# A change to a kernel

A Trainium2 kernel in raw Bass. Each change is traced through the code before it is run; then its result is given, and at the end why.

## The inputs

From the reference program:

~~~python
kernel_name = 'mk_dlrm_tower_d1_rec_r8_5dce54'
~~~

The reference program's inputs, by name, type and shape:

~~~text
dense_ctx: float32 [2048, 16]
ids: int32 [2048, 32]
tbl_0: float32 [1250, 256]
tbl_1: float32 [1000, 256]
tbl_2: float32 [1000, 256]
tbl_3: float32 [1000, 256]
tbl_4: float32 [12500, 256]
tbl_5: float32 [1250, 256]
tbl_6: float32 [1250, 256]
tbl_7: float32 [1000, 256]
tbl_8: float32 [12500, 256]
tbl_9: float32 [1000, 256]
tbl_10: float32 [1250, 256]
tbl_11: float32 [1000, 256]
tbl_12: float32 [12500, 256]
tbl_13: float32 [1000, 256]
tbl_14: float32 [1000, 256]
tbl_15: float32 [1000, 256]
tbl_16: float32 [12500, 256]
tbl_17: float32 [12500, 256]
tbl_18: float32 [1250, 256]
tbl_19: float32 [1000, 256]
tbl_20: float32 [1000, 256]
tbl_21: float32 [1000, 256]
tbl_22: float32 [12500, 256]
tbl_23: float32 [1250, 256]
tbl_24: float32 [1250, 256]
tbl_25: float32 [1000, 256]
tbl_26: float32 [1000, 256]
tbl_27: float32 [12500, 256]
tbl_28: float32 [1000, 256]
tbl_29: float32 [12500, 256]
tbl_30: float32 [1000, 256]
tbl_31: float32 [1000, 256]
W_top1: float32 [512, 512]
b_top1: float32 [512]
W_top2: float32 [512, 256]
b_top2: float32 [256]
W_top3: float32 [256, 1]
~~~

## The kernel

This version passes the check below. Lines that stand in the diff are not repeated here, as marked.

~~~python
import concourse.bass as bass
from concourse import mybir
from concourse.alu_op_type import AluOpType as ALU
from contextlib import ExitStack
F32 = mybir.dt.float32
F32R = mybir.dt.float32r
I32 = mybir.dt.int32
U32 = mybir.dt.uint32
ACT = mybir.ActivationFunctionType
P = 128
B = 2048
N = 32
D = 256
C = 16
H1 = 512
H2 = 256
PAIRS = N * (N - 1) // 2
FEAT = PAIRS + C
PAIR_AT = [r * (2 * N - r - 1) // 2 for r in range(N)]
KD = D // P
# ... lines 21 to 72 stand in the diff
        w2_sb = sb("w2_sb", [P, K1, H2])
        b2_sb = sb("b2_sb", [P, K2])
# ... lines 75 to 106 stand in the diff
        sel_done = sem("sel_done")
# ... lines 108 to 139 stand in the diff
            sp.dma_start(w2_sb[:, :, :], w2.rearrange("(k p) n -> p k n", p=P)).then_inc(consts_in, 16)
# ... lines 141 to 149 stand in the diff
                for par in range(2):
                    for c in range(BANKS):
                        pool.wait_ge(staged, r * (2 * BANKS) + (par * BANKS + c + 1))
                        pool.sem_inc(slots_taken, 1)
                        for t in range(4 * c, 4 * c + BANK[c]):
                            nc.gpsimd.indirect_dma_start(
                                out=rows[:, par, t, :], out_offset=None, in_=table,
                                in_offset=bass.IndirectOffsetOnAxis(ap=row_at[:, par, t:t + 1], axis=0),
                            ).then_inc(landed[par * BANKS + c], 16)
        @block.tensor
        def _(pe):
            def turn(par, c, rnd, n):
# ... lines 162 to 251 stand in the diff
                            select(n, d)
# ... lines 253 to 486 stand in the diff
        "w3": np.ascontiguousarray(np.asarray(W_top3).reshape(K2, P).T),
    }
    nc = bacc.Bacc("TRN2", target_bir_lowering=False, num_devices=1)
    args = [nc.dram_tensor(n, a.shape, mybir.dt.from_np(a.dtype), kind="ExternalInput").ap()
            for n, a in arrays.items()]
    y = nc.dram_tensor("y", (1, B), F32, kind="ExternalOutput").ap()
    dlrm_tower(nc, *args, y)
    result = run_bass_kernel_spmd(nc, [arrays], core_ids=[0])
    return result.results[0]["y"].reshape(B, 1)
~~~

## The check

Each version is built for the chip and then run in the instruction-level simulator with its race detector on. The run must end, and the outputs must be finite and agree with the reference within bounds. A version can fail by a data race, a semaphore race, a deadlock, NaN or inf, wrong values, a read of memory that it has not written, or a refusal by the build. The simulator fills memory that was never written with NaN and refuses most reads of bytes that still belong to an earlier tile.

## Change 1, to the kernel above

~~~diff
--- before.py
+++ after.py
@@ -21,52 +21,85 @@
 KF = FEAT // P
 K1 = H1 // P
 K2 = H2 // P
-NM = 2
+SELECTED = (26, 28, 30, 31)
+NM = len(SELECTED)
 NG = N - NM
+ORDER = [f for f in range(N) if f not in SELECTED] + list(SELECTED)
 VM = 1000
 KV = -(-VM // P)
 V_LAST = VM - (KV - 1) * P
-STEP = 64
+STEP = 32
 FPG = P // STEP
 TILES = NG // FPG
 STEPS = B // STEP
-BANKS = 4
-BANK = [4, 4, 4, TILES - 12]
-BLOCKS = STEP * N // P
-BPQ = 4
+BANK = [4, TILES - 4]
+BANKS = len(BANK)
 SPB = P // N
+BPU = STEP // SPB // BANKS
 GROUP = 512
 GROUPS = B // GROUP
 SPG = GROUP // STEP
 BPG = GROUP // SPB
 UPG = SPG * BANKS
-PPG = 2 * NM
+LOT = 256
+LOTS = B // LOT
+UPL = UPG * LOT // GROUP
 HOTS = KV // 2
+PIECES = NM * 2
 WHOLE, EARLY, LATE = (0, BPG), (0, 96), (96, 32)
-A0 = {"t1": 0, "t2": 4, "l1": 6, "l2": 8, "l3": 9, "all": 10}
-A1 = {"t1": 0, "t2": 4, "l1": 6, "l2": 8, "all": 9}
-BETWEEN = -1
-DENSE_PLAN = ([("t1", n, BETWEEN) for n in range(8)] + [("t2", k, 1 + k) for k in range(4)]
-              + [("l1", m, u) for m, u in enumerate((7, 9, 13, 15))]
-              + [("l2", 0, 18), ("l2", 1, 20), ("l3", 0, 22)])
-EARLY_PLAN = ([("t1", n, 24 + n // 3) for n in range(8)] + [("t2", k, 27 + k // 2) for k in range(4)]
-              + [("l1", m, u) for m, u in enumerate((29, 29, 30, 30))]
-              + [("l2", 0, 31), ("l2", 1, 31), ("l3", 0, 31)])
-SELECT_AT = [2 + 5 * p // 2 for p in range(PPG * (GROUPS - 1))]
+FILL = {"t1": 0, "t2": 8, "l1": 12, "l2": 16, "l3": 19}
+FILLS = (9, 10)
+INSIDE = 100
+DENSE_PLAN = ([("t1", n, INSIDE) for n in range(8)] + [("pair", n, n) for n in range(8)]
+              + [("t2", k, 8 + k) for k in range(4)] + [("l1", m, 12 + 2 * m) for m in range(4)]
+              + [("l2", 0, 20), ("l2", 1, 21), ("l3", 0, 23)])
+EARLY_PLAN = ([("t1", n, INSIDE + 24) for n in range(8)] + [("pair", n, 24 + n // 4) for n in range(8)]
+              + [("t2", k, 26 + k // 2) for k in range(4)]
+              + [("l1", m, 28 + m // 2) for m in range(4)]
+              + [("l2", 0, 30), ("l2", 1, 30), ("l3", 0, 31)])
+SELECT_AT = [1, 3, 5, 7, 9, 11, 13, 14]
+PAIRED = [8 - max(r for r in range(N) if PAIR_AT[r] <= (KF - 1 - n) * P) // 4 for n in range(KF)]
+def plan_of(g):
+    last = isinstance(g, int) and g == GROUPS - 1
+    pieces = []
+    if not isinstance(g, int) or g > 0:
+        pieces += [(k, n, u, g - 1, WHOLE) for k, n, u in DENSE_PLAN]
+    if last:
+        pieces += [(k, n, u, g, EARLY) for k, n, u in EARLY_PLAN]
+    for half in range(1 if last else 2):
+        lot = g * 2 + half + 1
+        for p, at in enumerate(SELECT_AT):
+            pieces.append(("sel", p, half * UPL + at, lot, half))
+            for c in range(HOTS):
+                unit = SELECT_AT[p - 1] if p and c < HOTS // 2 else at - 1
+                pieces.append(("hot", p * HOTS + c, half * UPL + unit, lot, half))
+    plan = {}
+    for kind, n, unit, d, part in sorted(pieces, key=lambda x: x[0] == "hot"):
+        plan.setdefault(unit, []).append((kind, n, d, part))
+    return plan
+def late_plan():
+    steps = [(k, n) for n in range(8) for k in ("t1", "pair")]
+    return steps + [(k, n) for k, n, _ in DENSE_PLAN if k not in ("t1", "pair")]
+def units_until(d, part):
+    if part is WHOLE:
+        return d * UPG + UPG
+    return (GROUPS - 1) * UPG + (part[0] + part[1]) // BPU
+def emptied(wait, done, d, fill):
+    wait(done[fill % 2], d * FILLS[fill % 2] + (fill // 2 + 1))
 def dlrm_tower(nc, table, ids, base, ident, tab_m, ids_m, chunk_row, ctx_rows, w1, b1, w2, b2, w3, y):
     stack = ExitStack()
     with stack:
         def sb(name, shape, dt=F32):
             return stack.enter_context(nc.sbuf_tensor(name, shape, dt))
-        def ps(name):
-            return stack.enter_context(nc.psum_tensor(name, [P, 512], F32))
+        def ps(name, cols=512):
+            return stack.enter_context(nc.psum_tensor(name, [P, cols], F32))
         def sem(name):
             return stack.enter_context(nc.semaphore(name))
         ids_sb = sb("ids_sb", [P, STEPS * TILES], I32)
         base_sb = sb("base_sb", [P, TILES])
         ident_sb = sb("ident_sb", [P, P])
         chunk_row_sb = sb("chunk_row_sb", [P, KV])
-        ids_m_sb = sb("ids_m_sb", [P, NM, B], I32)
+        ids_m_sb = sb("ids_m_sb", [P, 2, NM, LOT], I32)
         ctx_sb = sb("ctx_sb", [P, GROUPS, SPB, C])
         w1_sb = sb("w1_sb", [P, KF, H1])
         b1_sb = sb("b1_sb", [P, K1])
@@ -75,32 +108,38 @@
         w3_sb = sb("w3_sb", [P, K2])
         row_at = sb("row_at", [P, 2, TILES], U32)
         rows = sb("rows", [P, 2, TILES, D])
-        rows_t = sb("rows_t", [P, 2, KD, STEP * N])
+        rows_t = sb("rows_t", [P, 2, 2, KD, STEP * N], F32R)
         tab_hi = sb("tab_hi", [P, NM, KV, D], F32R)
         tab_lo = sb("tab_lo", [P, NM, KV, D], F32R)
-        hot = sb("hot", [P, HOTS, GROUP], F32R)
-        sel_t = sb("sel_t", [P, GROUPS, KD, NM, GROUP])
+        hot = sb("hot", [P, HOTS, LOT], F32R)
+        sel_t = sb("sel_t", [P, 2, KD, NM, LOT])
         gram = sb("gram", [P, N, BPG])
-        tab_raw = gram[:, :, :].rearrange("p a b -> p (a b)").rearrange(
-            "p (f c d) -> p f c d", f=NM, c=KV)
+        turned_m = sb("turned_m", [P, SPB, N, N])
+        flat = turned_m[:, :, :, :].rearrange("p s j i -> p (s j i)")
+        h1 = flat[:, 0:K1 * GROUP].rearrange("p (k n) -> p k n", k=K1)
+        h2 = flat[:, K1 * GROUP:(K1 + K2) * GROUP].rearrange("p (k n) -> p k n", k=K2)
+        tab_raw = [t.rearrange("p (f c d) -> p f c d", f=2, c=KV)
+                   for t in (gram[:, :, :].rearrange("p a b -> p (a b)"), flat)]
         feat = sb("feat", [P, SPB, FEAT])
-        h1 = feat
         feat_t = sb("feat_t", [P, KF, GROUP])
-        h2 = feat_t
-        y_sb = sb("y_sb", [1, B])
+        y_sb = sb("y_sb", [1, GROUP])
         turn_ps = [ps(f"turn_ps{k}") for k in range(KD)]
-        gram_ps = [ps(f"gram_ps{i}") for i in range(2)]
-        dense_ps = [ps(f"dense_ps{i}") for i in range(2)]
-        sel_ps = [ps(f"sel_ps{k}") for k in range(KD)]
+        gram_ps = [ps(f"gram_ps{i}", 1024) for i in range(2)]
+        four_ps = [gram_ps[i][:, j * 512:(j + 1) * 512] for i in range(2) for j in range(2)]
+        dense_ps = ps("dense_ps")
+        sel_ps = ps("sel_ps")[:, :].rearrange("p (k s) -> p k s", k=KD)
         ids_in, ids_rest_in, ident_in = sem("ids_in"), sem("ids_rest_in"), sem("ident_in")
         tab_in = [sem(f"tab_in{f}") for f in range(NM)]
-        ids_m_in, consts_in = sem("ids_m_in"), sem("consts_in")
+        chunk_row_in, consts_in = sem("chunk_row_in"), sem("consts_in")
+        ids_m_in = [sem(f"ids_m_in{i}") for i in range(2)]
         staged = sem("staged")
         slots_taken = sem("slots_taken")
         landed = [sem(f"landed{i}") for i in range(2 * BANKS)]
         turned = [sem(f"turned{k}") for k in range(KD)]
-        kept = [sem(f"kept{k}") for k in range(KD)]
-        gram_done = sem("gram_done")
+        kept_hi = [sem(f"kept_hi{k}") for k in range(KD)]
+        kept_lo = [sem(f"kept_lo{k}") for k in range(KD)]
+        first_hi, first_lo = sem("first_hi"), sem("first_lo")
+        multiplied = sem("multiplied")
         gram_kept = sem("gram_kept")
         split_hi, split_lo = sem("split_hi"), sem("split_lo")
         hot_done = sem("hot_done")
@@ -108,32 +147,27 @@
         sel_kept = sem("sel_kept")
         full = [sem(f"full{i}") for i in range(2)]
         done = [sem(f"done{i}") for i in range(2)]
-        act_went_on = sem("act_went_on")
+        paired = sem("paired")
         stored = sem("stored")
-        first_of = [A0, A1]
-        def bank_view(c):
-            f0 = sum(BANK[:c]) * FPG
-            return slice(f0, f0 + BANK[c] * FPG)
         block = stack.enter_context(nc.Block())
         @block.sync
         def _(sp):
             early = 2 * TILES
+            def load_ids_m(lot, par):
+                sp.dma_start(ids_m_sb[:, par, :, :],
+                             ids_m[:, bass.ds(lot * LOT, LOT)].partition_broadcast(P)
+                             ).then_inc(ids_m_in[par], 16)
             sp.dma_start(ids_sb[:, 0:early], ids[:, 0:early]).then_inc(ids_in, 16)
-            sp.dma_start(base_sb[:, :], base).then_inc(ids_in, 16)
-            sp.dma_start(ident_sb[:, :], ident).then_inc(ident_in, 16)
             for f in range(NM):
-                sp.dma_start(tab_raw[:, f, 0:KV - 1, :],
+                sp.dma_start(tab_raw[f // 2][:, f % 2, 0:KV - 1, :],
                              tab_m[f, 0:(KV - 1) * P, :].rearrange("(c p) d -> p c d", p=P)
                              ).then_inc(tab_in[f], 16)
-                sp.dma_start(tab_raw[0:V_LAST, f, KV - 1, :], tab_m[f, (KV - 1) * P:VM, :]
+                sp.dma_start(tab_raw[f // 2][0:V_LAST, f % 2, KV - 1, :], tab_m[f, (KV - 1) * P:VM, :]
                              ).then_inc(tab_in[f], 16)
                 if f == 0:
-                    sp.dma_start(chunk_row_sb[:, :], chunk_row).then_inc(ids_m_in, 16)
-                    sp.dma_start(ids_m_sb[:, :, 0:GROUP], ids_m[:, 0:GROUP].partition_broadcast(P)
-                                 ).then_inc(ids_m_in, 16)
+                    load_ids_m(0, 0)
+            load_ids_m(1, 1)
             sp.dma_start(ids_sb[:, early:], ids[:, early:]).then_inc(ids_rest_in, 16)
-            sp.dma_start(ids_m_sb[:, :, GROUP:], ids_m[:, GROUP:].partition_broadcast(P)
-                         ).then_inc(consts_in, 16)
             sp.dma_start(ctx_sb[:, :, :, :],
                          ctx_rows.rearrange("(g t) (s c) -> t g s c", t=BPG, c=C)).then_inc(consts_in, 16)
             sp.dma_start(w1_sb[:, :, :], w1.rearrange("(k p) n -> p k n", p=P)).then_inc(consts_in, 16)
@@ -141,9 +175,10 @@
             sp.dma_start(b1_sb[:, :], b1).then_inc(consts_in, 16)
             sp.dma_start(b2_sb[:, :], b2).then_inc(consts_in, 16)
             sp.dma_start(w3_sb[:, :], w3).then_inc(consts_in, 16)
-            sp.wait_ge(done[0], A0["all"] * (GROUPS + 1))
-            sp.dma_start(y, y_sb[:, :]).then_inc(stored, 16)
-            sp.wait_ge(stored, 16)
+            with sp.Fori(1, GROUPS) as g:
+                for par in range(2):
+                    sp.wait_ge(hot_done, g * (2 * PIECES * HOTS) + (par - 1) * (PIECES * HOTS))
+                    load_ids_m(g * 2 + par, par)
         @block.gpsimd
         def _(pool):
             with pool.Fori(0, STEPS // 2) as r:
@@ -162,90 +197,103 @@
                 pe.wait_ge(landed[par * BANKS + c], rnd * (16 * BANK[c]) + 16 * BANK[c])
                 for k in range(KD):
                     if not isinstance(n, int) or n > 0:
-                        pe.wait_ge(kept[k], n)
+                        pe.wait_ge(kept_lo[k], n)
                     for t in range(BANK[c]):
                         last = nc.tensor.transpose(turn_ps[k][:, t * P:(t + 1) * P],
                                                    rows[:, par, 4 * c + t, k * P:(k + 1) * P],
                                                    ident_sb[:, :])
                     last.then_inc(turned[k], 1)
-            def multiply(par, c, q):
+            def multiply(par, c, n):
                 if c == 0:
                     for k in range(KD):
-                        pe.wait_ge(kept[k], q + BANKS)
-                if not isinstance(q, int) or q >= 2:
-                    pe.wait_ge(gram_kept, q - 1)
-                for b in range(BPQ):
+                        pe.wait_ge(kept_lo[k], n + BANKS)
+                if not isinstance(n, int) or n >= 2:
+                    pe.wait_ge(gram_kept, n - 1)
+                for b in range(BPU):
                     for k in range(KD):
-                        at = (c * BPQ + b) * P
-                        x = rows_t[:, par, k, at:at + P]
-                        last = nc.tensor.matmul(gram_ps[c % 2][:, b * P:(b + 1) * P], x, x,
-                                                start=(k == 0), stop=(k == KD - 1))
-                last.then_inc(gram_done, 1)
-            def select(piece, g):
+                        at = (c * BPU + b) * P
+                        last = nc.tensor.matmul(
+                            gram_ps[c][:, b * 2 * P:(b + 1) * 2 * P].rearrange("p (h x) -> p h x", h=2),
+                            rows_t[:, par, 0, k, at:at + P], rows_t[:, par, :, k, at:at + P],
+                            start=(k == 0), stop=(k == KD - 1))
+                last.then_inc(multiplied, 1)
+            def select(piece, lot):
                 f, half = divmod(piece, 2)
-                pe.wait_ge(hot_done, g * (PPG * HOTS) + (piece + 1) * HOTS)
-                if isinstance(g, int) and g == 0 and half == 0:
+                pe.wait_ge(hot_done, lot * (PIECES * HOTS) + (piece + 1) * HOTS)
+                if isinstance(lot, int) and lot == 0 and half == 0:
                     pe.wait_ge(split_lo, 2 * f + 2)
-                if half == 0 and (f or not isinstance(g, int) or g):
-                    pe.wait_ge(sel_kept, g * NM + f)
+                if half == 0 and (f or not isinstance(lot, int) or lot):
+                    pe.wait_ge(sel_kept, lot * NM + f)
                 for k in range(KD):
                     for c in range(HOTS):
                         v = half * HOTS + c
                         rows_v = V_LAST if v == KV - 1 else P
                         for tab in (tab_hi, tab_lo):
                             last = nc.tensor.matmul(
-                                sel_ps[k][:, :], tab[0:rows_v, f, v, k * P:(k + 1) * P],
-                                hot[0:rows_v, c, :], start=(v == 0 and tab is tab_hi),
-                                stop=(v == KV - 1 and tab is tab_lo))
+                                sel_ps[:, k, :], tab[0:rows_v, f, v, k * P:(k + 1) * P],
+                                hot[0:rows_v, c, :], start=(v == 0 and k == 0 and tab is tab_hi),
+                                stop=(v == KV - 1 and k == KD - 1 and tab is tab_lo))
                 last.then_inc(sel_done, 1)
             def dense(kind, n, d, part):
-                i = n % 2
+                if kind == "pair":
+                    return
+                fill = FILL[kind] + n
+                bank = bank_for(four_ps, dense_ps, fill, part)
                 end = part[0] + part[1]
                 cols = SPB * part[1]
+                if kind == "t1" and n == 0:
+                    pe.wait_ge(gram_kept, units_until(d, part))
+                if fill > FILL["t2"] and part is not LATE:
+                    emptied(pe.wait_ge, done, d, 17 if kind == "l3" else fill - 1)
+                elif fill >= 4 and (kind == "t1" or part is LATE):
+                    emptied(pe.wait_ge, done, d, fill - 4)
+                elif kind == "t2":
+                    for i in range(2):
+                        if not isinstance(d, int) or d > 0:
+                            pe.wait_ge(done[i], d * FILLS[i])
+                elif not isinstance(d, int) or d > 0:
+                    pe.wait_ge(done[fill % 2], d * FILLS[fill % 2])
                 if kind == "t1":
-                    if n == 0:
-                        pe.wait_ge(gram_kept, quads_of(d, part))
-                    if n > 1 or not isinstance(d, int) or d > 0:
-                        pe.wait_ge(done[i], d * first_of[i]["all"] + n // 2)
                     for c in range(4):
-                        j = n * 4 + c
-                        if j < N - 1:
-                            last = nc.tensor.transpose(dense_ps[i][0:end, c * P:(c + 1) * P],
-                                                       gram[:, j, 0:end], ident_sb[:, :])
+                        j = N - 4 * (n + 1) + c
+                        last = nc.tensor.transpose(bank[0:end, c * P:(c + 1) * P],
+                                                   gram[:, j, 0:end], ident_sb[:, :])
                 elif kind == "t2":
-                    for b in range(2):
-                        pe.wait_ge(done[b], d * first_of[b]["all"] + (first_of[b]["t2"] + n // 2))
+                    pe.wait_ge(paired, d * 8 + PAIRED[n])
+                    k = KF - 1 - n
                     for c in range(SPB):
-                        last = nc.tensor.transpose(dense_ps[i][:, c * P:c * P + end],
-                                                   feat[0:end, c, n * P:(n + 1) * P],
+                        last = nc.tensor.transpose(bank[:, c * P:c * P + end],
+                                                   feat[0:end, c, k * P:(k + 1) * P],
                                                    ident_sb[0:end, 0:end])
                 elif kind == "l1":
-                    for b in range(2):
-                        pe.wait_ge(done[b], d * first_of[b]["all"] + (first_of[b]["l1"] + n // 2))
+                    emptied(pe.wait_ge, done, d, 10)
+                    emptied(pe.wait_ge, done, d, 11)
                     for k in range(KF):
-                        last = nc.tensor.matmul(dense_ps[i][:, 0:cols], w1_sb[:, k, n * P:(n + 1) * P],
+                        last = nc.tensor.matmul(bank[:, 0:cols], w1_sb[:, k, n * P:(n + 1) * P],
                                                 feat_t[:, k, 0:cols], start=(k == 0), stop=(k == KF - 1))
                 elif kind == "l2":
-                    for b in range(2):
-                        pe.wait_ge(done[b], d * first_of[b]["all"] + first_of[b]["l2"])
+                    emptied(pe.wait_ge, done, d, 14)
+                    emptied(pe.wait_ge, done, d, 15)
                     for k in range(K1):
-                        last = nc.tensor.matmul(dense_ps[i][:, 0:cols], w2_sb[:, k, n * P:(n + 1) * P],
+                        last = nc.tensor.matmul(bank[:, 0:cols], w2_sb[:, k, n * P:(n + 1) * P],
                                                 h1[:, k, 0:cols], start=(k == 0), stop=(k == K1 - 1))
                 else:
-                    pe.wait_ge(done[0], d * A0["all"] + A0["l3"])
-                    pe.wait_ge(done[1], d * A1["all"] + A1["all"])
+                    emptied(pe.wait_ge, done, d, 16)
+                    emptied(pe.wait_ge, done, d, 17)
                     for k in range(K2):
-                        last = nc.tensor.matmul(dense_ps[0][0:1, 0:cols], w3_sb[:, k:k + 1],
+                        last = nc.tensor.matmul(bank[0:1, 0:cols], w3_sb[:, k:k + 1],
                                                 h2[:, k, 0:cols], start=(k == 0), stop=(k == K2 - 1))
-                last.then_inc(full[i], 1)
+                last.then_inc(full[fill % 2], 1)
             def group(g, plan):
                 for u in range(UPG):
                     i, c = divmod(u, BANKS)
                     if not (isinstance(g, int) and g == GROUPS - 1 and i == SPG - 1):
                         turn((i + 1) % 2, c, g * (SPG // 2) + (i + 1) // 2, g * UPG + (u + BANKS))
-                    if u == 0:
-                        for kind, n, d, part in plan.get(BETWEEN, ()):
-                            dense(kind, n, d, part)
+                    for kind, n, d, part in plan.get(INSIDE + u, ()):
+                        dense(kind, n, d, part)
+                        if n == 7:
+                            emptied(pe.wait_ge, done, d, 6)
+                            emptied(pe.wait_ge, done, d, 7)
                     multiply(i % 2, c, g * UPG + u)
                     for kind, n, d, part in plan.get(u, ()):
                         if kind == "sel":
@@ -253,234 +301,252 @@
                         elif kind != "hot":
                             dense(kind, n, d, part)
             pe.wait_ge(ident_in, 16)
-            for p in range(PPG):
+            for p in range(PIECES):
+                if p == 2:
+                    for c in range(BANKS):
+                        turn(0, c, 0, c)
                 select(p, 0)
-            for c in range(BANKS):
-                turn(0, c, 0, c)
+            pe.wait_ge(first_lo, 1)
             group(0, plan_of(0))
-            pe.wait_ge(consts_in, 16 * 7)
+            pe.wait_ge(consts_in, 16 * 6)
             with pe.Fori(1, GROUPS - 1) as g:
                 group(g, plan_of(g))
             group(GROUPS - 1, plan_of(GROUPS - 1))
-            for kind, n, _ in DENSE_PLAN:
+            for kind, n in late_plan():
                 dense(kind, n, GROUPS, LATE)
         @block.vector
         def _(dve):
-            def keep_turned(par, c, n):
-                dve.wait_ge(turned[1], n + 1)
-                nc.vector.tensor_copy(
-                    rows_t[:, par, 1, :].rearrange("p (s f) -> p f s", f=N)[:, bank_view(c), :],
-                    turn_ps[1][:, 0:BANK[c] * P].rearrange("p (f s) -> p f s", s=STEP)).then_inc(kept[1], 1)
+            def keep_lo(par, c, k):
+                out, src = bank_of(rows_t, turn_ps, par, c, k, 1)
+                hi, _ = bank_of(rows_t, turn_ps, par, c, k, 0)
+                return nc.vector.tensor_tensor(out, src, hi.bitcast(F32), ALU.subtract)
+            def keep_lo_selected(par, i):
+                out, src = selected_of(rows_t, sel_t, par, i, 1)
+                hi, _ = selected_of(rows_t, sel_t, par, i, 0)
+                return nc.vector.tensor_tensor(out, src, hi.bitcast(F32), ALU.subtract)
+            def keep_turned(par, c, n, i, selected=True):
+                for k in range(KD):
+                    dve.wait_ge(kept_hi[k], n + 1)
+                    if k == KD - 1 and c == BANKS - 1 and selected:
+                        keep_lo_selected(par, i)
+                    keep_lo(par, c, k).then_inc(kept_lo[k], 1)
             def stage(par, c, step):
                 nc.vector.tensor_tensor(row_at[:, par, 4 * c:4 * c + BANK[c]],
                                         ids_sb[:, bass.ds(step * TILES + 4 * c, BANK[c])],
                                         base_sb[:, 4 * c:4 * c + BANK[c]], ALU.add).then_inc(staged, 1)
-            def keep_gram(c, q, first_block):
-                dve.wait_ge(gram_done, q + 1)
+            def keep_gram(c, n, first_block):
+                dve.wait_ge(multiplied, n + 1)
                 for s in range(SPB):
-                    own = gram_ps[c % 2][s * N:(s + 1) * N, :].rearrange("p (b x) -> p b x", b=BPQ)
-                    last = nc.vector.tensor_copy(
-                        gram[s * N:(s + 1) * N, :, first_block:first_block + BPQ].rearrange("p j b -> p b j"),
-                        own[:, :, s * N:(s + 1) * N])
+                    own = gram_ps[c][s * N:(s + 1) * N, :].rearrange("p (b h x) -> p b h x", b=BPU, h=2)
+                    last = nc.vector.scalar_tensor_tensor(
+                        out=gram[s * N:(s + 1) * N, :, first_block:first_block + BPU].rearrange(
+                            "p j b -> p b j"),
+                        in0=own[:, :, 0, s * N:(s + 1) * N], scalar=0.5,
+                        in1=own[:, :, 1, s * N:(s + 1) * N], op0=ALU.mult, op1=ALU.add)
                 last.then_inc(gram_kept, 1)
-            def build_hot(chunk, number, g):
+            def build_hot(chunk, lot, par):
                 f, v = divmod(chunk, KV)
                 c = v % HOTS
-                if c == 0 and (not isinstance(number, int) or number > 0):
-                    dve.wait_ge(sel_done, number)
-                nc.vector.tensor_scalar(hot[:, c, :], ids_m_sb[:, f, bass.ds(g * GROUP, GROUP)],
+                if chunk == 0:
+                    dve.wait_ge(ids_m_in[par], (lot - par) * 8 + 16)
+                if c == 0 and (not isinstance(lot, int) or lot or chunk):
+                    dve.wait_ge(sel_done, lot * PIECES + chunk // HOTS)
+                nc.vector.tensor_scalar(hot[:, c, :], ids_m_sb[:, par, f, :],
                                         chunk_row_sb[:, v:v + 1], None, ALU.is_equal).then_inc(hot_done, 1)
             def dense(kind, n, d, part, g):
-                if n % 2:
+                blocks = slice(part[0], part[0] + part[1])
+                if kind == "pair":
+                    if n % 2:
+                        emptied(dve.wait_ge, done, d, n)
+                    for r in range(N - 4 * (n + 1), N - 4 * n):
+                        if r < N - 1:
+                            last = nc.vector.tensor_tensor(
+                                feat[blocks, :, PAIR_AT[r]:PAIR_AT[r] + N - 1 - r],
+                                turned_m[blocks, :, r, r + 1:N], turned_m[blocks, :, r + 1:N, r], ALU.add)
+                    last.then_inc(paired, 1)
                     return
+                fill = FILL[kind] + n
+                if fill % 2:
+                    return
+                bank = bank_for(four_ps, dense_ps, fill, part)
                 cols = SPB * part[1]
-                blocks = slice(part[0], part[0] + part[1])
-                dve.wait_ge(full[0], d * A0["all"] + (A0[kind] + n // 2 + 1))
+                dve.wait_ge(full[0], d * FILLS[0] + (fill // 2 + 1))
                 if kind == "t1":
                     if n == 0:
                         nc.vector.tensor_copy(feat[blocks, :, PAIRS:FEAT], ctx_sb[blocks, g, :, :])
-                    for c in range(4):
-                        r = n * 4 + c
-                        src = dense_ps[0][blocks, c * P:(c + 1) * P].rearrange("p (s i) -> p s i", s=SPB)
-                        last = nc.vector.tensor_copy(feat[blocks, :, PAIR_AT[r]:PAIR_AT[r] + N - 1 - r],
-                                                     src[:, :, r + 1:N])
+                    last = nc.vector.tensor_copy(*columns_of(turned_m, bank, n, blocks))
                 elif kind == "t2":
-                    last = nc.vector.tensor_copy(
-                        feat_t[:, n, 0:cols].rearrange("p (s b) -> p s b", s=SPB),
-                        dense_ps[0][:, :].rearrange("p (s b) -> p s b", s=SPB)[:, :, blocks])
+                    last = nc.vector.tensor_copy(*features_of(feat_t, bank, n, blocks, cols))
                 elif kind == "l1":
-                    last = nc.vector.tensor_scalar(h1[:, n, 0:cols], dense_ps[0][:, 0:cols],
+                    last = nc.vector.tensor_scalar(h1[:, n, 0:cols], bank[:, 0:cols],
                                                    b1_sb[:, n:n + 1], 0.0, ALU.add, ALU.max)
-                elif kind == "l2":
-                    last = nc.vector.tensor_scalar(h2[:, n, 0:cols], dense_ps[0][:, 0:cols],
+                else:
+                    last = nc.vector.tensor_scalar(h2[:, n, 0:cols], bank[:, 0:cols],
                                                    b2_sb[:, n:n + 1], 0.0, ALU.add, ALU.max)
-                else:
-                    last = nc.vector.tensor_copy(
-                        y_sb[0:1, bass.ds(g * GROUP + part[0] * SPB, cols)].rearrange(
-                            "p (b s) -> p s b", s=SPB),
-                        dense_ps[0][0:1, 0:cols].rearrange("p (s b) -> p s b", s=SPB))
                 last.then_inc(done[0], 1)
             def group(g, plan):
+                last_group = isinstance(g, int) and g == GROUPS - 1
                 for u in range(UPG):
                     i, c = divmod(u, BANKS)
-                    last_group = isinstance(g, int) and g == GROUPS - 1
                     if not (last_group and i == SPG - 1):
-                        keep_turned((i + 1) % 2, c, g * UPG + (u + BANKS))
+                        keep_turned((i + 1) % 2, c, g * UPG + (u + BANKS), (i + 1) % SPG)
                     if not (last_group and i + 3 >= SPG):
                         stage((i + 1) % 2, c, g * SPG + (i + 3))
-                    if u == 0:
-                        for kind, n, d, part in plan.get(BETWEEN, ()):
-                            dense(kind, n, d, part, d)
-                    keep_gram(c, g * UPG + u, u * BPQ)
+                    for kind, n, d, part in plan.get(INSIDE + u, ()):
+                        dense(kind, n, d, part, d if part is WHOLE else GROUPS - 1)
+                    keep_gram(c, g * UPG + u, u * BPU)
                     for kind, n, d, part in plan.get(u, ()):
                         if kind == "hot":
-                            build_hot(n, d * PPG + n // HOTS, d)
+                            build_hot(n, d, (part + 1) % 2)
                         elif kind != "sel":
                             dense(kind, n, d, part, d if part is WHOLE else GROUPS - 1)
             dve.wait_ge(ids_in, 32)
             for par in range(2):
                 nc.vector.tensor_tensor(row_at[:, par, :], ids_sb[:, par * TILES:(par + 1) * TILES],
                                         base_sb[:, :], ALU.add).then_inc(staged, BANKS)
-            dve.wait_ge(ids_m_in, 32)
-            for p in range(PPG):
+            dve.wait_ge(chunk_row_in, 16)
+            for p in range(PIECES):
                 f, half = divmod(p, 2)
+                if p == 4:
+                    dve.wait_ge(ids_rest_in, 16)
+                    for c in range(BANKS):
+                        keep_turned(0, c, c, 0, selected=False)
+                        stage(0, c, 2)
                 if half == 0:
-                    for chunks, valid in ((slice(0, KV - 1), P), (slice(KV - 1, KV), V_LAST)):
-                        dve.wait_ge(split_hi, 2 * f + (1 if valid == P else 2))
-                        nc.vector.tensor_tensor(tab_lo[0:valid, f, chunks, :], tab_raw[0:valid, f, chunks, :],
-                                                tab_hi[0:valid, f, chunks, :].bitcast(F32),
-                                                ALU.subtract).then_inc(split_lo, 1)
+                    for v, (chunks, valid) in enumerate(((slice(0, KV - 1), P), (slice(KV - 1, KV), V_LAST))):
+                        dve.wait_ge(split_hi, 2 * f + v + 1)
+                        nc.vector.tensor_tensor(
+                            tab_lo[0:valid, f, chunks, :], tab_raw[f // 2][0:valid, f % 2, chunks, :],
+                            tab_hi[0:valid, f, chunks, :].bitcast(F32), ALU.subtract).then_inc(split_lo, 1)
                 for c in range(HOTS):
-                    build_hot(p * HOTS + c, p, 0)
-            dve.wait_ge(ids_rest_in, 16)
-            for c in range(BANKS):
-                keep_turned(0, c, c)
-                stage(0, c, 2)
-            dve.wait_ge(consts_in, 16 * 7)
+                    build_hot(p * HOTS + c, 0, 0)
+            dve.wait_ge(first_hi, 1)
+            keep_lo_selected(0, 0).then_inc(first_lo, 1)
+            dve.wait_ge(consts_in, 16 * 6)
             group(0, plan_of(0))
             with dve.Fori(1, GROUPS - 1) as g:
                 group(g, plan_of(g))
             group(GROUPS - 1, plan_of(GROUPS - 1))
-            for kind, n, _ in DENSE_PLAN:
+            for kind, n in late_plan():
                 dense(kind, n, GROUPS, LATE, GROUPS - 1)
         @block.scalar
         def _(act):
-            def keep_turned(par, c, n, g, i):
-                act.wait_ge(turned[0], n + 1)
-                last = nc.scalar.copy(
-                    rows_t[:, par, 0, :].rearrange("p (s f) -> p f s", f=N)[:, bank_view(c), :],
-                    turn_ps[0][:, 0:BANK[c] * P].rearrange("p (f s) -> p f s", s=STEP))
-                if c == BANKS - 1:
-                    if i == 0:
-                        act.wait_ge(sel_kept, g * NM + NM)
-                        act.sem_inc(act_went_on, 1)
-                    last = nc.scalar.copy(
-                        rows_t[:, par, :, :].rearrange("p k (s f) -> p k f s", f=N)[:, :, NG:N, :],
-                        sel_t[:, bass.ds(g, 1), :, :, i * STEP:(i + 1) * STEP].rearrange(
-                            "p g k f s -> p (g k) f s"))
-                last.then_inc(kept[0], 1)
-            def keep_selected(f, g, number):
-                act.wait_ge(sel_done, number * 2 + 2)
-                act.sem_inc(act_went_on, 1)
+            def keep_turned(par, c, n, i, lots=None):
                 for k in range(KD):
-                    last = nc.scalar.copy(
-                        sel_t[:, bass.ds(g, 1), k, f, :].rearrange("p g s -> p (g s)"), sel_ps[k][:, :])
+                    act.wait_ge(turned[k], n + 1)
+                    if k == KD - 1 and c == BANKS - 1 and lots is not None:
+                        if i % (SPG // 2) == 0:
+                            act.wait_ge(sel_kept, lots * NM)
+                        nc.scalar.copy(*selected_of(rows_t, sel_t, par, i, 0))
+                    nc.scalar.copy(*bank_of(rows_t, turn_ps, par, c, k, 0)).then_inc(kept_hi[k], 1)
+            def keep_selected(f, lot, par):
+                act.wait_ge(sel_done, lot * PIECES + 2 * (f + 1))
+                for k in range(KD):
+                    last = nc.scalar.copy(sel_t[:, par, k, f, :], sel_ps[:, k, :])
                 last.then_inc(sel_kept, 1)
-            def dense(kind, n, d, part):
-                if n % 2 == 0:
+            def dense(kind, n, d, part, g):
+                fill = FILL.get(kind, 0) + n
+                if kind == "pair" or fill % 2 == 0:
                     return
+                bank = bank_for(four_ps, dense_ps, fill, part)
                 cols = SPB * part[1]
                 blocks = slice(part[0], part[0] + part[1])
-                act.wait_ge(full[1], d * A1["all"] + (A1[kind] + n // 2 + 1))
+                act.wait_ge(full[1], d * FILLS[1] + (fill // 2 + 1))
                 if kind == "t1":
-                    for c in range(4):
-                        r = n * 4 + c
-                        if r < N - 1:
-                            src = dense_ps[1][blocks, c * P:(c + 1) * P].rearrange("p (s i) -> p s i", s=SPB)
-                            last = nc.scalar.copy(feat[blocks, :, PAIR_AT[r]:PAIR_AT[r] + N - 1 - r],
-                                                  src[:, :, r + 1:N])
+                    last = nc.scalar.copy(*columns_of(turned_m, bank, n, blocks))
                 elif kind == "t2":
-                    last = nc.scalar.copy(
-                        feat_t[:, n, 0:cols].rearrange("p (s b) -> p s b", s=SPB),
-                        dense_ps[1][:, :].rearrange("p (s b) -> p s b", s=SPB)[:, :, blocks])
+                    last = nc.scalar.copy(*features_of(feat_t, bank, n, blocks, cols))
                 elif kind == "l1":
-                    last = nc.scalar.activation(h1[:, n, 0:cols], dense_ps[1][:, 0:cols], ACT.Relu,
+                    last = nc.scalar.activation(h1[:, n, 0:cols], bank[:, 0:cols], ACT.Relu,
                                                 bias=b1_sb[:, n:n + 1])
+                elif kind == "l2":
+                    last = nc.scalar.activation(h2[:, n, 0:cols], bank[:, 0:cols], ACT.Relu,
+                                                bias=b2_sb[:, n:n + 1])
                 else:
-                    last = nc.scalar.activation(h2[:, n, 0:cols], dense_ps[1][:, 0:cols], ACT.Relu,
-                                                bias=b2_sb[:, n:n + 1])
+                    if not isinstance(d, int) or d > 0:
+                        act.wait_ge(stored, d * 16)
+                    last = nc.scalar.copy(y_sb[0:1, 0:cols].rearrange("p (b s) -> p s b", s=SPB),
+                                          bank[0:1, 0:cols].rearrange("p (s b) -> p s b", s=SPB))
                 last.then_inc(done[1], 1)
+                if kind == "l3":
+                    emptied(act.wait_ge, done, d, fill)
+                    act.dma_start(y[:, bass.ds(g * GROUP + part[0] * SPB, cols)],
+                                  y_sb[:, 0:cols]).then_inc(stored, 16)
             def group(g, plan):
                 for u in range(UPG):
                     i, c = divmod(u, BANKS)
                     if not (isinstance(g, int) and g == GROUPS - 1 and i == SPG - 1):
-                        at = (g, i + 1) if i + 1 < SPG else (g + 1, 0)
-                        keep_turned((i + 1) % 2, c, g * UPG + (u + BANKS), *at)
-                    if u == 0:
-                        for kind, n, d, part in plan.get(BETWEEN, ()):
-                            dense(kind, n, d, part)
+                        keep_turned((i + 1) % 2, c, g * UPG + (u + BANKS), (i + 1) % SPG,
+                                    g * 2 + ((i + 1) * 2 // SPG + 1))
+                    for kind, n, d, part in plan.get(INSIDE + u, ()):
+                        dense(kind, n, d, part, d if part is WHOLE else GROUPS - 1)
                     for kind, n, d, part in plan.get(u, ()):
                         if kind == "sel":
                             if n % 2:
-                                keep_selected(n // 2, d, d * NM + n // 2)
+                                keep_selected(n // 2, d, (part + 1) % 2)
                         elif kind != "hot":
-                            dense(kind, n, d, part)
+                            dense(kind, n, d, part, d if part is WHOLE else GROUPS - 1)
+            act.dma_start(base_sb[:, :], base).then_inc(ids_in, 16)
+            act.dma_start(ident_sb[:, :], ident).then_inc(ident_in, 16)
+            act.dma_start(chunk_row_sb[:, :], chunk_row).then_inc(chunk_row_in, 16)
             for f in range(NM):
                 act.wait_ge(tab_in[f], 32)
                 for chunks, valid in ((slice(0, KV - 1), P), (slice(KV - 1, KV), V_LAST)):
-                    nc.scalar.copy(tab_hi[0:valid, f, chunks, :], tab_raw[0:valid, f, chunks, :]
+                    nc.scalar.copy(tab_hi[0:valid, f, chunks, :], tab_raw[f // 2][0:valid, f % 2, chunks, :]
                                    ).then_inc(split_hi, 1)
-            for f in range(NM):
-                keep_selected(f, 0, f)
-            for c in range(BANKS):
-                keep_turned(0, c, c, 0, 0)
-            act.wait_ge(consts_in, 16 * 7)
+                if f == 1:
+                    keep_selected(0, 0, 0)
+                    for c in range(BANKS):
+                        keep_turned(0, c, c, 0)
+            for f in range(1, NM):
+                keep_selected(f, 0, 0)
+            act.wait_ge(sel_kept, NM)
+            nc.scalar.copy(*selected_of(rows_t, sel_t, 0, 0, 0)).then_inc(first_hi, 1)
+            act.wait_ge(consts_in, 16 * 6)
             group(0, plan_of(0))
             with act.Fori(1, GROUPS - 1) as g:
                 group(g, plan_of(g))
             group(GROUPS - 1, plan_of(GROUPS - 1))
-            for kind, n, _ in DENSE_PLAN:
-                dense(kind, n, GROUPS, LATE)
-def plan_of(g):
-    pieces = []
-    if not isinstance(g, int):
-        pieces = [(k, n, u, g - 1, WHOLE) for k, n, u in DENSE_PLAN]
-    elif g == GROUPS - 1:
-        pieces = [(k, n, u, g - 1, WHOLE) for k, n, u in DENSE_PLAN]
-        pieces += [(k, n, u, g, EARLY) for k, n, u in EARLY_PLAN]
-    else:
-        for p, unit in enumerate(SELECT_AT):
-            of, piece = p // PPG + 1, p % PPG
-            for c in range(HOTS):
-                pieces.append(("hot", piece * HOTS + c, unit - 2 + c // 2, of, None))
-            pieces.append(("sel", piece, unit, of, None))
-        pieces.sort(key=lambda x: x[0] == "hot")
-    plan = {}
-    for kind, n, unit, d, part in pieces:
-        plan.setdefault(unit, []).append((kind, n, d, part))
-    return plan
-def quads_of(d, part):
-    if isinstance(d, int) and d >= GROUPS - 1:
-        return (GROUPS - 1) * UPG + (part[0] + part[1]) // BPQ
-    return d * UPG + UPG
+            for kind, n in late_plan():
+                dense(kind, n, GROUPS, LATE, GROUPS - 1)
+            act.wait_ge(stored, 16 * (GROUPS + 1))
+def bank_for(four_ps, dense_ps, fill, part):
+    return four_ps[fill % 4] if fill < FILL["t2"] or part is LATE else dense_ps
+def bank_of(rows_t, turn_ps, par, c, k, lo):
+    f0 = sum(BANK[:c]) * FPG
+    return (rows_t[:, par, lo, k, :].rearrange("p (s f) -> p f s", f=N)[:, f0:f0 + BANK[c] * FPG, :],
+            turn_ps[k][:, 0:BANK[c] * P].rearrange("p (f s) -> p f s", s=STEP))
+def selected_of(rows_t, sel_t, par, i, lo):
+    lot, step = divmod(i, SPG // 2)
+    return (rows_t[:, par, lo, :, :].rearrange("p k (s f) -> p k f s", f=N)[:, :, NG:N, :],
+            sel_t[:, lot, :, :, step * STEP:(step + 1) * STEP])
+def columns_of(turned_m, bank, n, blocks):
+    j0 = N - 4 * (n + 1)
+    return (turned_m[blocks, :, j0:j0 + 4, :],
+            bank[blocks, :].rearrange("p (j s i) -> p s j i", j=4, s=SPB))
+def features_of(feat_t, bank, n, blocks, cols):
+    return (feat_t[:, KF - 1 - n, 0:cols].rearrange("p (s b) -> p s b", s=SPB),
+            bank[:, :].rearrange("p (s b) -> p s b", s=SPB)[:, :, blocks])
 def kernel(dense_ctx, ids, W_top1, b_top1, W_top2, b_top2, W_top3, **tables):
     import numpy as np
     import concourse.bacc as bacc
     from concourse.bass_utils import run_bass_kernel_spmd
-    parts = [np.asarray(tables[f"tbl_{f}"]) for f in range(NG)]
-    first = np.cumsum([0] + [t.shape[0] for t in parts[:-1]])
-    ids = np.asarray(ids)
+    parts = [np.asarray(tables[f"tbl_{f}"]) for f in ORDER]
+    first = np.cumsum([0] + [t.shape[0] for t in parts[:NG - 1]])
+    ids = np.asarray(ids)[:, ORDER]
+    pairs = [sorted((ORDER[i], ORDER[j])) for i in range(N) for j in range(i + 1, N)]
+    w1_rows = [PAIR_AT[i] + j - i - 1 for i, j in pairs] + list(range(PAIRS, FEAT))
     arrays = {
-        "table": np.concatenate(parts, axis=0),
+        "table": np.concatenate(parts[:NG], axis=0),
         "ids": np.ascontiguousarray(ids[:, :NG].reshape(STEPS, STEP, TILES, FPG)
                                     .transpose(3, 1, 0, 2).reshape(P, STEPS * TILES)),
         "base": np.repeat(first.reshape(TILES, FPG).T, STEP, axis=0).astype(np.float32),
         "ident": np.eye(P, dtype=np.float32),
-        "tab_m": np.stack([np.asarray(tables[f"tbl_{f}"]) for f in range(NG, N)]),
+        "tab_m": np.stack(parts[NG:]),
         "ids_m": np.ascontiguousarray(ids[:, NG:].T),
         "chunk_row": (np.arange(KV)[None, :] * P + np.arange(P)[:, None]).astype(np.float32),
         "ctx_rows": np.asarray(dense_ctx).reshape(B // SPB, SPB * C),
-        "w1": np.asarray(W_top1),
+        "w1": np.asarray(W_top1)[w1_rows],
         "b1": np.ascontiguousarray(np.asarray(b_top1).reshape(K1, P).T),
         "w2": np.asarray(W_top2),
         "b2": np.ascontiguousarray(np.asarray(b_top2).reshape(K2, P).T),
~~~

### Trace

1. Hunks in order.
 - Constants: NM 2→4, NG 28, STEP 32, FPG 4, TILES 7, STEPS 64, BANK [4,3], BANKS 2, BPU = 32/4/2 = 4, GROUPS 4, SPG 16, BPG 128, UPG 32, LOT 256, UPL 16, HOTS 4, PIECES 8; plans rewritten.
 - Buffers: ids_m_sb double buffered; rows_t gains a hi/lo axis in F32R; hot, sel_t shrink; turned_m is new and aliased by h1, h2 and half of tab_raw; gram aliases the other half; y_sb is one group.
 - PSUM: turn_ps 2 banks, gram_ps 2×1024 columns (4 banks), dense_ps 1, sel_ps 1: eight banks.
 - Semaphores: kept_hi/lo, first_hi/lo, multiplied, paired, chunk_row_in, ids_m_in[2]; stored now counts per group.
 - SP: base, ident, chunk_row move to the ACT queue; an ids_m loop replaces the final store.
 - PE, DVE, ACT bodies are rewritten; the host permutes features and w1 rows.

2. SBUF space per partition, in bytes. ids_sb 64·7·4 = 1792; base 28; ident 512; chunk_row 32; ids_m 2·4·256·4 = 8192; ctx 4·4·16·4 = 1024; w1: FEAT = 496+16 = 512, KF = 4, 4·512·4 = 8192; b1 16; w2 4·256·4 = 4096; b2 8, w3 8; row_at 56; rows 2·7·256·4 = 14336; rows_t 2·2·2·1024·4 = 32768; tab_hi and tab_lo 4·8·256·4 = 32768 each; hot 4·256·4 = 4096; sel_t 2·2·4·256·4 = 16384; gram 32·128·4 = 16384; turned_m 4·32·32·4 = 16384; feat 4·512·4 = 8192; feat_t 4·512·4 = 8192; y_sb 2048. The sum is about 208,000 bytes: 1792+28+512+32 = 2364; +8192 = 10556; +1024 = 11580; +8192 = 19772; +16+4096+16 = 23900; +56 = 23956; +14336 = 38292; +32768 = 71060; +65536 = 136596; +4096 = 140692; +16384 = 157076; +32768 = 189844; +8192+8192 = 206228; +2048 = 208276. The Trainium skill's SBUF page puts the usable size near 208 KiB, which is 212,992. The margin is about 4,500 bytes; alignment padding of a few tens of bytes on each of the small tensors stays under that. It fits.

3. Aliases. tab_raw slices are 2·8·256 = 4096 floats, exactly gram and flat. h1 is 4·512 = 2048, h2 is 1024, inside 4096. Does gram get written before tab_raw is split? DVE's keep_gram comes after its own split_lo instructions in order, and each split_lo waits split_hi by ACT; ACT's read of tab_raw is over then. DVE's own read is over too: PE's `select` waits for `split_lo` and then raises `sel_done`, and DVE waits for `sel_done` before `keep_gram`. Closed by the waits for `split_hi`, `split_lo` and `sel_done`.

4. Prologue. PE: select(0) waits hot_done 4, split_lo 2. select(1) waits hot_done 8. DVE for p=1, c=0 waits sel_done 1. Then PE turn(0,c,0,c) for c = 0,1, with n=0 and 1: n=1 waits kept_lo[k] ≥ 1. Before kept_lo, DVE needs p==4. PE select(2) is after turn(c=1), which needs kept_lo[0] ≥ 1 from DVE at p==4. DVE at p=2 builds hot: chunk 16, c=0 waits sel_done ≥ 16//4+0... chunk is p·HOTS + c = 8 for p=2, `chunk // HOTS` = 2, so it waits sel_done ≥ 2, met by select(0) and select(1). p=3: chunk 12 waits sel_done ≥ 3, which is select(2). Does PE reach select(2) before DVE reaches p==4? PE at p==2 does turn(0,0,0,0) and then turn(0,1,0,1), which waits `pe.wait_ge(kept_lo[k], n)` with n=1. kept_lo[0] is incremented only by DVE's keep_turned, at p == 4. DVE at p=3 needs sel_done 3, from PE after that turn. This looks like a cycle, so the indices need checking.

5. Checking step 4. build_hot's argument is `p * HOTS + c`, with KV = ceil(1000/128) = 8 and HOTS = 4. divmod(chunk, 8): p=2 gives f=1, v=0; p=3 gives f=1, v=4, c=0. The wait is `lot * PIECES + chunk // HOTS` = 0 + 12//4 = 3. The guard `c == 0 and (... or chunk)` holds. sel_done is incremented once at the end of each select, so 3 needs select(2). PE's loop: `if p == 2: for c in range(BANKS): turn(0, c, 0, c)` stands before `select(p, 0)`, so both turns precede select(2). In turn, the printed hunk shows `if not isinstance(n, int) or n > 0: pe.wait_ge(kept_lo[k], n)`; n = 1 for c = 1, as the fourth parameter of `turn(par, c, rnd, n)`. Only keep_turned increments kept_lo, via `keep_lo(par, c, k).then_inc(kept_lo[k], 1)`, and DVE calls it first under `if p == 4`. DVE is in order, so p=3's `dve.wait_ge(sel_done, 3)` stands before it.

6. Is there another route around? Could DVE p loop start p==4 before the p=3 hot? `for p in range(PIECES)` with the p==4 test at its head runs after p=0..3 complete. sel_done at that time is 2. So DVE waits sel_done ≥ 3; PE waits kept_lo[0] ≥ 1; ACT, at f=1, after `keep_selected(0, 0, 0)` (sel_done 2), has kept_hi[0], kept_hi[1] for c=0 and then waits turned[0] ≥ 2, which PE has not issued. All three stand still. Waits inside the Block are explicit and each engine's instructions run in program order, so no schedule avoids this. PE's reorder window, by the tensor page, only pulls LDWEIGHTS ahead, not past a wait for a later matmul.

7. Remaining places, briefly. multiply's output is [p, 2, 128] with 256 columns, b=0,1 in the first bank and b=2,3 in the second, so each output fits a bank. Opening b=1 with start clears b=0's bits, but b=0's group is finished by then, as k is the inner loop. sel_ps shares one bank for k=0 and 1: start only at k=0, v=0, with half 1 coming later; k=1's first matmul finds cleared bits and overwrites. That is sound.

8. four_ps shares gram_ps: t1 in INSIDE waits gram_kept at units_until(d), and the next multiply follows `emptied` 6 and 7 for n == 7. Fills 0–3 are covered by fills 4–7's waits. keep_lo reads one PSUM input and one SBUF input, while keep_gram's `in0` and `in1` both read PSUM. The Trainium skill's PSUM page says a VectorE instruction may take at most one PSUM tensor input, with the second read as zeros and no error. That is a second fault, giving wrong values or a refusal if the builder checks it; whether it checks is not shown.

9. Ranking. The two-PSUM-input `scalar_tensor_tensor` is reached only in group 0, after the prologue. On the printed lines the prologue cannot finish: PE at `kept_lo[0] >= 1`, DVE at `sel_done >= 3`, ACT at `turned[0] >= 2`. The stop is certain on every schedule. A build refusal over the two PSUM inputs would come earlier, but no printed line shows such a check. The forecast is a deadlock in the prologue.

Verdict before the run: it deadlocks (chance of passing: 4 in 100).

### Result

The version was refused by the build.

~~~text
AssertionError: scalar_tensor_tensor: in0 and in1 cannot both be in PSUM; an instruction reads at most one non-scalar input from PSUM (copy one to SBUF first)
  line 317, in dlrm_tower: @block.vector
  line 426, in _: group(0, plan_of(0))
  line 397, in group: keep_gram(c, g * UPG + u, u * BPU)
  line 341, in keep_gram: last = nc.vector.scalar_tensor_tensor(
~~~

## Trying a fix

Step 8 found this fault: `keep_gram` at line 341 gives `in0` and `in1` of `scalar_tensor_tensor` from `gram_ps`. One part must go through SBUF, with a wait before its reuse. The stop of steps 4 to 6 and the even `pair` pieces' missing wait are mended too.

~~~diff
--- before.py
+++ after.py
@@ -142,4 +142,5 @@
         multiplied = sem("multiplied")
         gram_kept = sem("gram_kept")
+        halved = sem("halved")
         split_hi, split_lo = sem("split_hi"), sem("split_lo")
         hot_done = sem("hot_done")
@@ -339,9 +340,13 @@
                 for s in range(SPB):
                     own = gram_ps[c][s * N:(s + 1) * N, :].rearrange("p (b h x) -> p b h x", b=BPU, h=2)
-                    last = nc.vector.scalar_tensor_tensor(
-                        out=gram[s * N:(s + 1) * N, :, first_block:first_block + BPU].rearrange(
-                            "p j b -> p b j"),
-                        in0=own[:, :, 0, s * N:(s + 1) * N], scalar=0.5,
-                        in1=own[:, :, 1, s * N:(s + 1) * N], op0=ALU.mult, op1=ALU.add)
+                    out = gram[s * N:(s + 1) * N, :, first_block:first_block + BPU].rearrange("p j b -> p b j")
+                    last = nc.vector.tensor_scalar(out, own[:, :, 0, s * N:(s + 1) * N],
+                                                   0.5, None, ALU.mult)
+                last.then_inc(halved, 1)
+                dve.wait_ge(halved, n + 1)
+                for s in range(SPB):
+                    own = gram_ps[c][s * N:(s + 1) * N, :].rearrange("p (b h x) -> p b h x", b=BPU, h=2)
+                    out = gram[s * N:(s + 1) * N, :, first_block:first_block + BPU].rearrange("p j b -> p b j")
+                    last = nc.vector.tensor_tensor(out, out, own[:, :, 1, s * N:(s + 1) * N], ALU.add)
                 last.then_inc(gram_kept, 1)
             def build_hot(chunk, lot, par):
@@ -357,6 +362,5 @@
                 blocks = slice(part[0], part[0] + part[1])
                 if kind == "pair":
-                    if n % 2:
-                        emptied(dve.wait_ge, done, d, n)
+                    emptied(dve.wait_ge, done, d, n)
                     for r in range(N - 4 * (n + 1), N - 4 * n):
                         if r < N - 1:
@@ -408,5 +412,5 @@
             for p in range(PIECES):
                 f, half = divmod(p, 2)
-                if p == 4:
+                if p == 3:
                     dve.wait_ge(ids_rest_in, 16)
                     for c in range(BANKS):
~~~

Each vector instruction now reads at most one PSUM tensor, and `halved` orders the half product before its sum in `gram`. With `p == 3`, `kept_lo` reaches 1 before DVE asks for `sel_done` 3, so PE can go on to `select(2)`. No SBUF is added and one semaphore is. The new waits count only earlier DVE or ACT work. The remaining risk is a hidden fault in the large rewrite, such as a shape, a race or the near-full SBUF. Chance of passing: 66 in 100.

The patched version passed the check.

The run confirms that the build accepts the split product and that the check ends with right values; it was not run on a chip. The patch cures the fault and keeps the hi/lo scheme, but gives up the fused instruction: each `keep_gram` issues eight vector instructions for four, with a wait on `halved` between. Neither `if p == 3:` nor the unconditional `emptied` in `pair` was tested alone, so the run proves neither necessary.

## Why change 1 failed

The deciding rule is one PSUM tensor input per VectorE instruction, which the Trainium skill's PSUM page states; the constant 0.5 is no tensor. The kernel given first was protected because its `keep_gram` used `tensor_copy`, with a single input. The build emits every instruction and executes no wait, so its assertion comes before any semaphore can block.

On a chip. The build refuses this version, so no program exists and nothing reaches a chip.

The trace in hindsight. Step 9 went wrong in the ranking. Step 8 had found the offending instruction and its rule, but step 9 put it after the prologue because it "is reached only in group 0", and discounted a build refusal because "no printed line shows such a check". `keep_gram` is in fact called in every group, and the whole program is emitted before anything runs. The check's text lists "a refusal by the build". An illegal operand pair, certain from the printed views, should have ranked first.

The cycle in steps 4 to 6 recounts correctly from the printed waits. It is a second fault that the refusal hid, and no run showed it by itself. Its rule is that an engine must not wait for a count whose producer waits for that engine's later work. In the patched version `if p == 3:` puts `keep_turned` before the hot build that waits for `sel_done` 3, which opens the cycle.

Step 4's "chunk 16" for p = 2 was a slip; the chunk is 8, as its next clause says. The space sum of 208,276 bytes recounts. No step looked at the wait of the even `pair` pieces, which the fix adds.

To carry over. When a change adds a VectorE instruction with two tensor inputs, or moves an input of one, trace both tensor inputs to their allocations. If both are PSUM, rank the build's refusal ahead of any deadlock that needs the program to run.
